# A change to a kernel

A Trainium2 kernel in Tile. Each change is traced through the code before it is run; then its result is given, and at the end why.

## The inputs

From the reference program:

~~~python
kernel_name = 'mk_gps_d1_gnn_r8_a1f707'
~~~

The reference program's inputs, by name, type and shape:

~~~text
x: float32 [1250, 512]
src: int32 [40000]
dst: int32 [40000]
edge_attr_20: float32 [40000, 20]
edge_attr_3: float32 [40000, 3]
edge_weight: float32 [40000]
L0_gnn_W_in2f_s: float32 [128, 128]
L0_gnn_W_in2f_v: float32 [128, 128]
L0_gnn_Wf1: float32 [20, 128]
L0_gnn_bf1: float32 [128]
L0_gnn_Wf2: float32 [128, 768]
L0_gnn_bf2: float32 [768]
L0_gnn_W1_s: float32 [256, 128]
L0_gnn_W1_v: float32 [256, 128]
L0_gnn_W2_s: float32 [128, 128]
L0_gnn_W2_v: float32 [128, 128]
L0_mix_Wq: float32 [512, 512]
L0_mix_bq: float32 [512]
L0_mix_Wk: float32 [512, 512]
L0_mix_bk: float32 [512]
L0_mix_Wv: float32 [512, 512]
L0_mix_bv: float32 [512]
L0_mix_Wo: float32 [512, 512]
L0_mix_bo: float32 [512]
L0_mix_gamma: float32 [512]
L0_mix_beta: float32 [512]
L0_ffn_router_w: float32 [8, 512]
L0_ffn_w_gate: float32 [8, 512, 1024]
L0_ffn_w_up: float32 [8, 512, 1024]
L0_ffn_w_down: float32 [8, 1024, 512]
~~~

## The kernel

This version passes the check below. Parts that the changes do not touch are left out, as marked.

~~~python
import math
from contextlib import ExitStack
import concourse.bass as bass
import concourse.tile as tile
from concourse import mybir
from concourse.masks import make_identity
from concourse.ap import dram_disjoint_views
from concourse._compat import with_exitstack
F32 = mybir.dt.float32
F32R = mybir.dt.float32r
BF16 = mybir.dt.bfloat16
F16 = mybir.dt.float16
# ... lines 13 to 16 left out
PSUM = bass.MemoryType.PSUM
DRAM = bass.MemoryType.DRAM
P = 128
N = 1250
D = 512
C = 128
E = 40000
NT = (N + P - 1) // P
NCH = (E + P - 1) // P
GC = 4
GL = 8
LE = GL * P
NG = (E + LE - 1) // LE
WN = 42
# ... lines 31 to 51 left out
def gps_layer(ctx: ExitStack, tc: tile.TileContext, a, out):
    nc = tc.nc
    V, S, T, G = nc.vector, nc.scalar, nc.tensor, nc.gpsimd
    consts = ctx.enter_context(tc.tile_pool(name="consts", bufs=1))
    dram = ctx.enter_context(tc.tile_pool(name="dram", bufs=1, space=DRAM))
    def row_bcast(pool, name, width):
        t = pool.tile([P, width], F32, name=name + "_b")
# ... lines 59 to 62 left out
    S.preload_act_table_set("natural_log_exp_and_others")
# ... lines 64 to 66 left out
    G.iota(jp, pattern=[[1, P]], base=0, channel_multiplier=-1)
    lower = consts.tile([P, P], F32, name="lower")
    V.tensor_scalar(lower, jp, 0.0, None, op0=OP.is_lt)
    trash_i = consts.tile([P, 1], I32, name="trash_i")
    G.iota(trash_i, pattern=[[0, 1]], base=N, channel_multiplier=1)
# ... lines 72 to 78 left out
    V.tensor_scalar(trash1, trash, 1.0, None, op0=OP.add)
    num_i = consts.tile([P, P], I32, name="num_i")
    G.iota(num_i, pattern=[[1, P]], base=0, channel_multiplier=0)
    num = consts.tile([P, P], F32, name="num")
    V.tensor_copy(num, num_i)
    before = consts.tile([P, P], BF16, name="before")
    V.tensor_scalar(before, jp, 0.0, None, op0=OP.is_gt)
# ... lines 86 to 88 left out
    G.iota(first_i, pattern=[[SB * P, NE]], base=0, channel_multiplier=0)
# ... lines 90 to 92 left out
    G.iota(e_i, pattern=[[-1, NE]], base=NE, channel_multiplier=0)
# ... lines 94 to 102 left out
    rel_d = dram.tile([NG, LE], BF16, name="rel_d")
    to_d = dram.tile([P, NCH], F16, name="to_d")
    yb_d = dram.tile([9, NCH * P], BF16, name="yb_d")
    def rsqrt(pool, r, v, width, n=P):
        y = pool.tile([P, width], F32, name="rs_y")
        S.activation(y[:n], v, AF.Ln)
        S.activation(y[:n], y[:n], AF.Exp, scale=-0.5)
# ... lines 110 to 114 left out
    def norm_stats(pool, src):
        mv = pool.tile([P, NT, 2], F32, name="mv")
        V.memset(mv, 1.0)
        for t in range(NT):
            n = rows(t)
            st = pool.tile([P, 6], F32, name="bnst", bufs=3)
            V.bn_stats(st[:n], src[:n, t, :])
# ... lines 122 to 127 left out
    def normed(dst, src, mv, r, t):
        n = rows(t)
        V.tensor_scalar(dst, src, mv[:n, t, 0:1], r[:n, t:t + 1],
                        op0=OP.subtract, op1=OP.mult)
    def softplus_shifted(pool, dst, src, n, w, bias=None, scale=1.0):
        b = 0.0 if bias is None else bias
        u = pool.tile([P, w], F32, name="sp_u")
        S.activation(u[:, :n], src, AF.Abs, bias=b, scale=scale)
        S.activation(u[:, :n], u[:, :n], AF.Exp, scale=-1.0)
        S.activation(u[:, :n], u[:, :n], AF.Ln, bias=one, scale=1.0)
        r = pool.tile([P, w], F32, name="sp_r")
        if bias is None:
            V.tensor_scalar(r[:, :n], src, scale, 0.0, op0=OP.mult, op1=OP.max)
        else:
            V.tensor_scalar(r[:, :n], src, bias, 0.0, op0=OP.add, op1=OP.max)
        return lambda: V.scalar_tensor_tensor(dst, u[:, :n], -LOG2, r[:, :n],
                                              op0=OP.add, op1=OP.add)
    ep = ExitStack()
    epool = ep.enter_context(tc.tile_pool(name="epool", bufs=1))
    ry0 = epool.tile([P, NCH], F32, name="ry0")
    yc = epool.tile([P, NCH, 3], F32, name="yc")
    to_f = epool.tile([P, NCH], F32, name="to_f")
    row_i = epool.tile([P, NCH], I32, name="row_i")
    jb_i = epool.tile([1, NG], I32, name="jb_i")
    bad_i = epool.tile([1, 1], I32, name="bad_i")
    p2s = ExitStack()
    k2 = {}
    def edge_constants():
        p2 = p2s.enter_context(tc.tile_pool(name="p2", bufs=1, side="right"))
        k2['w1r'] = w1r = p2.tile([96, C], F32, name="w1r")
# ... lines 158 to 165 left out
        k2['w1s'] = w1s = p2.tile([96, C], F32R, name="w1s")
        V.tensor_copy(w1s, w1r)
        V.tensor_sub(w1s[64:96], w1r[64:96], w1s[64:96].bitcast(F32))
        k2['stack'] = stack = []
        for k in range(3):
            st = p2.tile([96, LE], F32R, name=f"st{k}")
            V.memset(st.bitcast(F32), 1.0)
            stack.append(st)
            yield
        k2['w2r'] = w2r = p2.tile([P, 4 * C], F32, name="w2r")
# ... lines 176 to 178 left out
        k2['w2s'] = w2s = p2.tile([P, 2, 4 * C], F32R, name="w2s")
# ... lines 180 to 182 left out
        k2['b2r'] = b2r = p2.tile([64, 4 * C], F32, name="b2r")
# ... lines 184 to 188 left out
        k2['b2s'] = b2s = p2.tile([64, 4 * C], F32R, name="b2s")
        V.tensor_copy(b2s, b2r)
        V.tensor_sub(b2s[32:64], b2r[32:64], b2s[32:64].bitcast(F32))
        k2['half'] = half = p2.tile([P, 1], F32, name="half")
        V.memset(half, 0.5)
        wn_i = p2.tile([P, 1], I32, name="wn_i")
        k2['win_no'] = win_no = p2.tile([P, 1], F32, name="win_no")
        nc.sync.dma_start(wn_i, a["win_no"])
        yield
        yield
        V.tensor_copy(win_no, wn_i)
        sel_f = p2.tile([9, 3, WN], F32, name="sel_f")
        k2['sel'] = sel = p2.tile([9, 3, WN], BF16, name="sel")
        nc.sync.dma_start(sel_f, a["sel"].rearrange("k (i n) -> k i n", i=3))
        yield
# ... lines 204 to 222 stand in the diff
        w_in = p1.tile([P, 2, 2, C], F32R, name="w_in")
        wk, wv = (p1.tile([P, 2, 4, D], F32R, name=k) for k in ("wk", "wv"))
        kv = p1.tile([P, 4, P], F32, name="kv")
        nil = p1.tile([1, 2 * (P + 2)], F32R, name="nil")
        vts = [p1.tile([P, 4, P + 2], F32, name=f"vt{k}") for k in range(2)]
        pkv = [ps1kv.tile([P, 2, P + 2], F32, name=f"pkv{k}") for k in range(2)]
        bad = p1.tile([P, 2], F32, name="bad")
        ZW = MW // 8
        zero = p1.tile([P, ZW], F32, name="zero")
        def zero_sums(k):
            nc.sync.dma_start(
                sums[k * P:(k + 1) * P, :].rearrange("p (j c) -> p j c", j=8),
# ... lines 235 to 246 stand in the diff
            V.memset(nil.bitcast(F32), 0.0)
            for vt in vts:
                V.memset(vt[:, :, P:], 1.0)
# ... lines 250 to 255 stand in the diff
            k = 0
            for l, r_ in PASSES:
                for j in range(4):
                    k += 1
                    T.matmul(ps[:n], lhs[:, l, j, :n], rhs[:, r_, j, :], start=False, stop=(k == 12))
        def blocks(k):
            if k == "Wo":
                return [a[k][j * P:(j + 1) * P, :] for j in range(4)]
            v = a[k][C:D, :].rearrange("(c i) f -> i c f", i=3)
            return [a[k][0:C, :]] + [v[i] for i in range(3)]
        def split_weights(parts, eng):
            raws = {}
            todo = [(dst, j, src) for dst, k in parts for j, src in enumerate(blocks(k))]
            for i in range(0, len(todo) + 2, 2):
                for k in (i, i + 1):
                    if k < len(todo):
                        raws[k] = p1w.tile([P, D], F32, name="w_raw", bufs=4)
                        nc.sync.dma_start(raws[k], todo[k][2])
                yield
                for k in (i - 2, i - 1):
                    if 0 <= k < len(todo):
                        dst, j, _ = todo[k]
                        raw = raws.pop(k)
                        S.copy(dst[:, 0, j, :], raw)
                        eng.tensor_sub(dst[:, 1, j, :], raw, dst[:, 0, j, :].bitcast(F32))
        def small_weights():
            w_raw = p1w.tile([P, 2, C], F32, name="w_in_raw", bufs=1)
            nc.sync.dma_start(w_raw[:, 0, :], a["W_in2f_s"])
            nc.sync.dma_start(w_raw[:, 1, :], a["W_in2f_v"])
            pb = top.enter_context(tc.tile_pool(name="pb", bufs=1, side="right"))
            b_raw = pb.tile([P, 2, D], F32, name="b_raw")
            G.memset(b_raw, 0.0)
            for b, k in enumerate(("bk", "bv", "bq", "bo")):
                for o in (0, 32):
                    o += 64 * (b // 2)
                    nc.sync.dma_start(b_raw[o:o + 1, b % 2, :],
                                      a[k].rearrange("(o d) -> o d", o=1))
            ones = pb.tile([P, P], F32, name="ones")
            V.memset(ones, 1.0)
            V.tensor_copy(ones_r, ones)
            yield
            yield
            S.copy(w_in[:, 0], w_raw)
            G.tensor_sub(w_in[:, 1], w_raw, w_in[:, 0].bitcast(F32))
            G.tensor_copy(bias_r, b_raw)
            for o in (32, 96):
                G.tensor_sub(bias_r[o:o + 32], b_raw[o:o + 32], bias_r[o:o + 32].bitcast(F32))
            top.close()
            yield
            for w, k in ((gamma_b, "gamma"), (beta_b, "beta")):
                nc.sync.dma_start(w, bass.AP(tensor=a[k].tensor, offset=a[k].offset,
                                             ap=[[0, P], [1, D]]))
            yield
            with tc.tile_pool(name="pf", bufs=2, side="right") as pf:
                feats = features(pf)
                for _ in directions():
                    next(feats, None)
                    yield
                for _ in feats:
                    yield
            ready.append(True)
        def norm_steps(src, dst, n, k):
            bn = p1w.tile([P, 6], F32, name=k + "bn")
            mv1 = p1w.tile([P, 2], F32, name=k + "mv")
            V.bn_stats(bn[:n], src)
            V.bn_aggr(mv1[:n], bn[:n])
            ve, r1, y, h = (p1w.tile([P, 1], F32, name=k + v) for v in ("ve", "r1", "y", "h"))
            V.tensor_scalar(ve[:n], mv1[:n, 1:2], LN_EPS, None, op0=OP.add)
            S.activation(y[:n], ve[:n], AF.Ln)
            S.activation(y[:n], y[:n], AF.Exp, scale=-0.5)
# ... lines 326 to 330 left out
            V.tensor_scalar(dst, src, mv1[:n, 0:1], r1[:n], op0=OP.subtract, op1=OP.mult)
            yield
        def load_x(t):
            xin = p1w.tile([P, D], F32, name="xin", bufs=3)
            nc.sync.dma_start(xin[:rows(t)], a["x"][t * P:t * P + rows(t), :])
            return xin
        def by_feature(t, got):
            n = rows(t)
            zT = p1w.tile([P, 2, 4, P], F32R, name="zT", bufs=4)
            ps = ps1.tile([P, 4, P], F32, name="ps")
# ... lines 341 to 349 left out
            got.append(zT)
        def elu1(dst, ps, n):
            e = p1w.tile([P, D], F32, name="elu_e")
# ... lines 353 to 357 left out
        def node(t):
            n = rows(t)
            xin = load_x(t)
            yield
            yield
            yield from norm_steps(xin[:n], x[:n, t, :], n, "x")
            got = []
            yield from by_feature(t, got)
            zT, = got
            pk = ps1k.tile([P, D], F32, name="pk")
            product(pk, n, zT, wk, 0)
            yield
            pv = ps1k.tile([P, D], F32, name="pk")
            product(pv, n, zT, wv, 1)
            kb = p1w.tile([P, D], F32, name="kb", bufs=4)
            yield from elu1(kb[:n], pk, n)
            vt = vts[t % 2]
            S.copy(vt[:n, :, :P], pv[:n].rearrange("p (j c) -> p j c", j=4))
            pt = ps1.tile([P, 4, C], F32, name="ps")
            for j in range(4):
                for k, (l, r_) in enumerate(PASSES):
                    T.matmul(pt[:n, j, :], zT[:, l, j, :n], w_in[:, r_, min(j, 1), :],
                             start=(k == 0), stop=(k == 2))
            yield
            for j in range(4):
                T.matmul(pkv[j // 2][:, j % 2, :], kb[:n, j * P:(j + 1) * P], vt[:n, j, :],
                         start=False, stop=(t == NT - 1 and j % 2 == 1))
            tb = p1w.tile([P, D], F32, name="tb")
            S.activation(tb[:n], pt[:n].rearrange("p j c -> p (j c)"), AF.Copy,
                         scale=1.0 / math.sqrt(C))
            yield
            nc.sync.dma_start(table[t * P:t * P + n, :], tb[:n])
            for l in range(3):
                t3 = p1w.tile([P, D], BF16, name="t3", bufs=3)
                S.copy(t3[:n], tb[:n])
                yield
                nc.sync.dma_start(tab3[l, t * P:t * P + n, :], t3[:n])
                if l < 2:
                    G.tensor_sub(tb[:n], tb[:n], t3[:n])
                    yield
        def values_out():
            for j in range(4):
                for h in range(2):
                    b = slice(64 * h, 64 * h + 64)
# ... lines 402 to 411 stand in the diff
                T.transpose(pkt[:, j, :], kv[:, j, :], ident)
            yield
            kvt = p1.tile([P, 4, P], F32, name="kvt")
            S.copy(kvt, pkt)
            yield
# ... lines 417 to 430 stand in the diff
            yield from by_feature(t, got)
            zT, = got
            pq = ps1k.tile([P, D], F32, name="pk")
            product(pq, n, zT, wq, 2)
            yield
# ... lines 436 to 445 stand in the diff
            pt = transposed()
            yield
            qT = p1w.tile([P, 4, P], F32, name="qT")
            S.copy(qT[:, :, :n], pt[:, :, :n])
            yield
            pden = ps1.tile([P, NH], F32, name="ps")
            for j in range(4):
                T.matmul(pden[:n, 2 * j:2 * j + 2], qT[:, j, :n], ksum[:, j, :],
                         start=True, stop=True)
            yield
            den = p1w.tile([P, NH], F32, name="den")
            V.tensor_scalar(den[:n], pden[:n], 1e-6, None, op0=OP.max)
            V.reciprocal(den[:n], den[:n])
            V.tensor_mul(q[:n], q[:n], den[:n, :, None].to_broadcast([n, NH, 64]))
            yield
            xin = load_x(t)
            pt = transposed()
            yield
            qT = p1w.tile([P, 2, 4, P], F32R, name="zT", bufs=4)
            S.copy(qT[:, 0, :, :n], pt[:, :, :n])
            yield
# ... lines 467 to 477 stand in the diff
            yield from norm_steps(y[:n], y[:n], n, "y")
            G.tensor_mul(y[:n], y[:n], gamma_b[:n])
            yield
            G.tensor_add(x[:n, t, :], xin[:n], y[:n])
        pos = p1.tile([P, 2], F16, name="pos")
        cnt = p1.tile([P, NCH, 4], F32, name="cnt")
        CB = P // 2
        pcs = ps1c.tile([P, 2, CB, 4], F32, name="pcs")
        QC = 10
        ids_of, eqs = {}, {}
        def counted(k):
            for j0, j1, lo, hi in ((0, 2, 0, NCH), (2, 3, 0, NCH - 1), (3, 4, 2, NCH)):
                u0, u1 = max(lo, k * CB), min(hi, (k + 1) * CB)
                S.copy(cnt[:, u0:u1, j0:j1], pcs[:, k % 2, u0 - k * CB:u1 - k * CB, j0:j1])
        def load_ids(q):
            lo, hi = max(q - 1, 0), min(q + QC + 2, NCH)
            ids = ptw.tile([P, (QC + 3) * P], F16, name="ids", bufs=3)
            nc.sync.dma_start(ids[:, :(hi - lo) * P],
                              bass.AP(tensor=to_d.tensor, offset=to_d.offset + lo * P,
                                      ap=[[0, P], [1, (hi - lo) * P]]))
            ids_of[q] = ids
        def compare(d):
# ... lines 500 to 502 left out
            eq = ptw.tile([P, 4, P], F16, name="eq", bufs=2 * EQ)
            V.tensor_scalar(eq[:, :a1 - a0, :].rearrange("p c e -> p (c e)"),
                            ids_of[q][:, (a0 - lo) * P:(a1 - lo) * P],
                            to_f[:, d:d + 1], None, op0=OP.is_equal)
# ... lines 507 to 518 left out
        def same_targets():
# ... lines 520 to 526 left out
            done = 0
            for d in range(0, NCH, EQ):
                for k in range(d, min(d + EQ, NCH)):
                    compare(k)
                for k in range(done, d):
                    count(k)
                done = d
                yield
            for k in range(done, NCH):
# ... lines 536 to 540 left out
            while not ready:
                yield
            yield from targets()
        def targets():
            pt_ = top.enter_context(tc.tile_pool(name="pt", bufs=1, side="right"))
# ... lines 546 to 561 left out
            pm = ps1.tile([P, NCH], F32, name="ps")
            T.matmul(pm, before, many, start=True, stop=True)
            pt = ps1.tile([P, NCH], F32, name="ps")
            T.matmul(pt, ones_b, many, start=True, stop=True)
            yield
            run = [pt_.tile([P, NCH], F32, name=f"run{k}") for k in range(2)]
            V.tensor_copy(run[0], pt)
            k, d = 0, 1
            while d < NCH:
# ... lines 571 to 574 left out
            slot = pt_.tile([P, NCH], F32, name="slot")
            V.tensor_sub(slot, run[k], pt)
            V.tensor_add(slot, slot, pm)
            yield
            mx = pt_.tile([P, 1], F32, name="mx")
            V.tensor_scalar(mx, run[k][:, NCH - 1:], OV + 0.5, None, op0=OP.is_gt)
            bsum = pt_.tile([P, 1], F32, name="bsum")
            V.tensor_add(bsum, bad[:, 0:1], bad[:, 1:2])
            V.tensor_add(bsum, bsum, mx)
            bb = pt_.tile([P, 1], BF16, name="bb")
            V.tensor_copy(bb, bsum)
            pb = ps1.tile([P, 1], F32, name="ps")
# ... lines 587 to 593 left out
            V.tensor_add(own, to_f, base[:, 0])
# ... lines 595 to 609 left out
            top.close()
            yield from edge_constants()
        def directions():
            pd = top.enter_context(tc.tile_pool(name="pd", bufs=1, side="right"))
# ... lines 614 to 653 left out
            top.close()
            pd = top.enter_context(tc.tile_pool(name="pd", bufs=1, side="right"))
            fg_i = pd.tile([NG, LE], I32, name="fg_i")
# ... lines 657 to 660 left out
            fg = pd.tile([NG, LE], F32, name="fg")
            V.tensor_copy(fg, fg_i)
            yield
            jb = pd.tile([NG, 1], F32, name="jb")
# ... lines 665 to 668 left out
            rel = pd.tile([NG, LE], BF16, name="rel")
# ... lines 670 to 675 left out
            V.tensor_reduce(bad[:NG, 0:1], fg, AX.X, OP.max)
            yield
            V.tensor_reduce(bad[:NG, 1:2], fg, AX.X, OP.min)
# ... lines 679 to 683 left out
            jb_r = p1.tile([1, NG], I32, name="jb_r")
            nc.sync.dma_start(jb_r, a["from_g"][:, 0:1].rearrange("g o -> o g"))
            yield
            jb_f = p1.tile([1, NG], F32, name="jb_f")
# ... lines 688 to 693 left out
            top.close()
# ... lines 695 to 698 left out
        def features(pfp):
            fs = {}
            for q in range(FP + 2):
                if q >= 2:
                    cols = slice((q - 2) * FW, (q - 1) * FW)
                    nc.sync.dma_start(flat[1][:, cols], fs[q - 2][1].bitcast(F32))
                    nc.sync.dma_start(flat[2][:, cols], fs[q - 2][2].bitcast(F32))
                if q < FP:
                    fs[q] = [pfp.tile([P, FW], F32 if k == "fr" else F32R, name=k)
                             for k in ("fr", "fh", "fl")]
                    nc.sync.dma_start(fs[q][0], flat[0][:, q * FW:(q + 1) * FW])
                if 1 <= q <= FP:
                    fr, fh, fl = fs[q - 1]
                    S.copy(fh, fr)
# ... lines 713 to 726 stand in the diff
            for _ in range(k):
                advance()
                at_round[0] += 1
                if at_round[0] > ZF and (at_round[0] % 2 == 0 or at_round[0] > ZS):
# ... lines 731 to 737 stand in the diff
        jobs.append(same_targets())
        for t in range(2, NT):
            jobs.insert(t, node(t))
# ... lines 741 to 763 stand in the diff
        pyb = {}
        groups, hidden, hots, filt, took, dotp = {}, {}, {}, {}, {}, {}
        def load_group(g):
            lo = g * LE
            w = min(LE, NCH * P - lo)
            st = stack[g % 3]
            for o, d in ((0, f_hi), (32, f_lo), (64, f_hi)):
                nc.sync.dma_start(st[o:o + RBF, :w].bitcast(F32), d[:, lo:lo + w])
            rb = p2w.tile([W3, LE], BF16, name="rb", bufs=3)
            nc.sync.dma_start(rb[:, :w], bass.AP(tensor=rel_d.tensor, offset=rel_d.offset + lo,
                                                 ap=[[0, W3], [1, w]]))
            yr = p2w.tile([9, LE], BF16, name="yr", bufs=3)
            nc.sync.dma_start(yr[:, :w], yb_d[:, lo:lo + w])
            j = nc.values_load(jb_i[0:1, g:g + 1], engines=[mybir.EngineType.SP],
                               min_val=0, max_val=N - WN,
                               skip_runtime_bounds_check_because="it is clamped to that above")
            t3 = p2w.tile([W3, D], BF16, name="t3", bufs=3)
            tv = p2w.tile([W3, C], F32, name="tv", bufs=3)
            for k in range(3):
                nc.sync.dma_start(t3[k * WN:(k + 1) * WN, :], tab3[k, bass.ds(j, WN), :])
                nc.sync.dma_start(tv[k * WN:(k + 1) * WN, :],
                                  table[bass.ds(j, WN), (k + 1) * C:(k + 2) * C])
            groups[g] = (st, rb, yr, t3, tv)
        def hots_start(g):
            _, rb, _, _, _ = groups[g]
            w = min(LE, NCH * P - g * LE)
            ha = p2w.tile([W3, LE], BF16, name="ha")
            V.tensor_scalar(ha[:, :w], rb[:, :w], win_no[:W3], None, op0=OP.is_equal)
            hb = p2w.tile([W3, LE], F32, name="hb")
            hots[g] = (ha, hb)
        def half_w(hg):
            return min(GC * P, NCH * P - hg * GC * P)
        def hots_y(hg):
            g, o = hg // 2, (hg % 2) * GC * P
            w = half_w(hg)
            ha, hb = hots[g]
            yr = groups[g][2]
            py = ps2.tile([P, GC * P], F32, name="ph", bufs=1)
            T.matmul(py[:W3, :w], sel.rearrange("k i n -> k (i n)"), yr[:, o:o + w],
                     start=True, stop=True)
            pyb[hg] = py
        def hots_b(hg):
            g, o = hg // 2, (hg % 2) * GC * P
            w = half_w(hg)
            ha, hb = hots[g]
            V.tensor_mul(hb[:, o:o + w], ha[:, o:o + w], pyb.pop(hg)[:W3, :w])
        def hidden_units(hg):
            st, o = groups[hg // 2][0], (hg % 2) * GC * P
            w = half_w(hg)
            ph = ps2.tile([P, GC * P], F32, name="ph", bufs=1)
            T.matmul(ph[:, :w], w1s, st[:, o:o + w], start=True, stop=True)
            u = p2w.tile([P, GC * P], F32, name="u")
            S.activation(u[:, :w], ph[:, :w], AF.Abs)
            yield
            h = p2w.tile([P, GC * P], F32, name="h")
            V.tensor_scalar(h[:, :w], ph[:, :w], 0.0, None, op0=OP.max)
            S.activation(u[:, :w], u[:, :w], AF.Exp, scale=-1.0)
            yield
            S.activation(u[:, :w], u[:, :w], AF.Ln, bias=half, scale=0.5)
            yield
            G.tensor_add(h[:, :w], h[:, :w], u[:, :w])
            yield
            yield
            hs = p2w.tile([P, 2, GC * P], F32R, name="hs", bufs=4)
            S.copy(hs[:, 0, :w], h[:, :w])
            yield
            V.tensor_sub(hs[:, 1, :w], h[:, :w], hs[:, 0, :w].bitcast(F32))
            hidden[hg] = hs
        def products(c):
            hg, k = divmod(c, GC)
            g = hg // 2
            cols = slice(k * P, (k + 1) * P)
            eo = slice((c % GL) * P, (c % GL + 1) * P)
            pw = ps2.tile([P, 4, C], F32, name="pw")
            hs = hidden[hg]
            pwf = pw.rearrange("p j f -> p (j f)")
            T.matmul(pwf, ones_r[0:64], b2s, start=True, stop=False)
            for x_, y_ in ((1, 0), (0, 1), (0, 0)):
                T.matmul(pwf, hs[:, x_, cols], w2s[:, y_], start=False, stop=(x_ + y_ == 0))
            filt[c] = pw
            pg = ps2.tile([P, 4, C], F32, name="pg")
            _, _, _, t3, tv = groups[g]
            ha, hb = hots[g]
            T.matmul(pg.rearrange("p j f -> p (j f)"), ha[:, eo], t3, start=True, stop=True)
            took[c] = pg
        def dots(hg, k):
            c = hg * GC + k
            if c >= NCH:
                return
            if k == 0:
                dotp[hg] = ps2.tile([P, GC, C], F32, name="pd")
            eo = slice((c % GL) * P, (c % GL + 1) * P)
            T.matmul(dotp[hg][:, k, :], hots[hg // 2][1][:, eo], groups[hg // 2][4],
                     start=True, stop=True)
        scaled, whole = {}, {}
        def scale(c):
            w = p2w.tile([P, 4, C], F32, name="w", bufs=3)
            S.activation(w, filt.pop(c), AF.Copy, scale=ry0[:, c:c + 1])
            scaled[c] = w
        def messages(c):
            w, pg, pd = scaled.pop(c), took.pop(c), dotp[c // GC]
            m = p2w.tile([P, 9 * C + 16], F32, name="m", bufs=5)
            mb = m[:, :9 * C].rearrange("p (j f) -> p j f", j=9)
            G.tensor_copy(m[:, 9 * C:], to_f[:, c:c + 1].to_broadcast([P, 16]))
            V.tensor_mul(mb[:, 0:2, :], pg[:, 0:1, :].to_broadcast([P, 2, C]), w[:, 0:2, :])
            V.tensor_mul(mb[:, 6:9, :], pg[:, 1:4, :], w[:, 3:4, :].to_broadcast([P, 3, C]))
            V.tensor_mul(mb[:, 2, :], pd[:, c % GC, :], w[:, 2, :])
            V.tensor_scalar(mb[:, 3, :], mb[:, 0, :], yc[:, c, 0:1], None, op0=OP.mult)
            whole[c] = m
        def added(c):
            m = whole.pop(c)
            mb = m[:, :9 * C].rearrange("p (j f) -> p j f", j=9)
            for i in (1, 2):
                S.activation(mb[:, 3 + i, :], mb[:, 0, :], AF.Copy, scale=yc[:, c, i:i + 1])
            G.indirect_dma_start(
                out=sum_views[c % 3][:, :],
# ... lines 880 to 925 stand in the diff
            px = ps2.tile([P, P], F32, name="ph", bufs=1)
            idb = pl.tile([P, P], F32, name="idb")
            V.tensor_copy(idb, idc.to_broadcast([P, P]))
            T.transpose(px, idb, ident)
            same = pl.tile([P, P], F32, name="same")
            V.tensor_scalar(same, px, idc, None, op0=OP.is_equal)
            scr = pl.tile([P, P], F32, name="scr")
            cn = pl.tile([P, 1], F32, name="cn")
            V.scalar_tensor_tensor(scr, px, idc, lower, op0=OP.is_equal, op1=OP.mult, accum_out=cn)
            off = pl.tile([P, 1], F32, name="off")
            V.tensor_sub(off, trash, idc)
            V.scalar_tensor_tensor(off, cn, 0.5, off, op0=OP.is_gt, op1=OP.mult)
            ri = pl.tile([P, 1], I32, name="ri")
            V.scalar_tensor_tensor(ri, off, float(k * R1), idc, op0=OP.add, op1=OP.add)
            acc = pl.tile([P, MW], F32, name="acc")
            V.memset(acc[:, 8 * C:], 0.0)
            for hf in range(2):
                pa = ps2.tile([P, 4 * C], F32, name="pw")
                T.matmul(pa, same, o[:, hf * 512:(hf + 1) * 512], start=True, stop=True)
                S.copy(acc[:, hf * 512:(hf + 1) * 512], pa)
            G.indirect_dma_start(out=dst[:, :],
                                 out_offset=bass.IndirectOffsetOnAxis(ap=ri[:, 0:1], axis=0),
                                 in_=acc, in_offset=None, compute_op=OP.add)
        with tc.manual_schedule():
            late = []
            for b in range(OV // P):
                o = pl.tile([P, MW], F32, name="o", bufs=OV // P)
                nc.sync.dma_start(o, sums[RO + b * P:RO + (b + 1) * P, :])
                late.append(o)
# ... lines 955 to 959 left out
        with tc.If(bad_v > 0):
# ... lines 961 to 968 left out
            with tc.For_i(0, NCH, 1) as c:
# ... lines 970 to 977 left out
                V.tensor_copy(tk, to_f[:, bass.ds(c, 1)])
                ph = ps2.tile([P, P], F32, name="ph", bufs=1)
# ... lines 980 to 982 left out
                S.activation(u, u, AF.Exp, scale=-1.0)
                S.activation(u, u, AF.Ln, bias=half, scale=0.5)
                V.scalar_tensor_tensor(h, ph, 0.0, u, op0=OP.max, op1=OP.add)
                pw = ps2.tile([P, 4, C], F32, name="pw")
# ... lines 987 to 989 left out
                S.activation(w, pw, AF.Copy, scale=rk)
                g = pl.tile([P, 4, C], F32, name="g_s")
                G.indirect_dma_start(out=g.rearrange("p j f -> p (j f)"), out_offset=None,
# ... lines 993 to 1007 left out
        p2x.close()
    ep.close()
    with tc.tile_pool(name="p3", bufs=1) as p3, \
            tc.tile_pool(name="p3w", bufs=2) as p3w, \
            tc.tile_pool(name="ps3", bufs=8, space=PSUM) as ps3:
# ... lines 1013 to 1019 left out
        for t in range(NT):
# ... lines 1021 to 1029 left out
            for hf in range(2):
                pt = ps3.tile([P, 4, P], F32, name="ps")
                for j in range(4):
                    T.transpose(pt[:, j, :n], s0[:n, 4 * hf + j, :], ident[:n, :n])
                (S.copy if hf else V.tensor_copy)(sT[:, 4 * hf:4 * hf + 4, :n], pt[:, :, :n])
# ... lines 1035 to 1041 left out
            softplus_shifted(p3w, h[:, 0, :n], p1t[:, 0, :n], n, P, scale=i1)()
# ... lines 1043 to 1050 left out
    with tc.tile_pool(name="p4", bufs=1) as p4, \
            tc.tile_pool(name="p4w", bufs=2) as p4w, \
            tc.tile_pool(name="ps4", bufs=8, space=PSUM) as ps4:
# ... lines 1054 to 1061 left out
        for t in range(NT):
# ... lines 1063 to 1067 left out
            pt = ps4.tile([P, 4, P], F32, name="ps")
            for j in range(4):
                T.transpose(pt[:, j, :n], z[:n, j * P:(j + 1) * P], ident[:n, :n])
            zT = p4w.tile([P, 4, P], F32, name="zT")
            S.copy(zT[:, :, :n], pt[:, :, :n])
# ... lines 1073 to 1080 left out
        G.iota(dmy_i, pattern=[[P, NT]], base=1, channel_multiplier=1)
# ... lines 1082 to 1084 left out
        V.tensor_scalar(valid, tok, float(N), None, op0=OP.is_le)
        oh = p4.tile([P, 2, NT, NE], F32, name="oh")
        def best(l, k):
            top = p4.tile([P, NT], F32, name=f"top{k}")
            V.tensor_reduce(top, l, AX.X, OP.max)
            eq = p4.tile(shape, F32, name=f"eq{k}")
            V.tensor_tensor(eq, l, top[:, :, None].to_broadcast(shape), OP.is_equal)
            V.tensor_mul(eq, eq, rank)
            first = p4.tile([P, NT], F32, name=f"first{k}")
            V.tensor_reduce(first, eq, AX.X, OP.max)
            V.tensor_tensor(oh[:, k], rank, first[:, :, None].to_broadcast(shape), OP.is_equal)
            return top
# ... lines 1097 to 1112 left out
        T.matmul(pos, before, mb, start=True, stop=False)
# ... lines 1114 to 1117 left out
        slots = p4.tile(shape, F32, name="slots")
# ... lines 1119 to 1122 left out
        slot = p4.tile([P, 2, NT], F32, name="slot")
# ... lines 1124 to 1128 left out
        V.tensor_scalar(si, si, 7, None, op0=OP.arith_shift_right)
# ... lines 1130 to 1135 left out
        with tc.tile_pool(name="p4t", bufs=1) as p4t:
# ... lines 1137 to 1146 left out
            for k in range(2):
                V.tensor_mul(id_blk[:, k * NT:(k + 1) * NT], at_blk[:, k],
                             idv[:, :, None].to_broadcast([P, NT, NS]))
                G.tensor_mul(at_blk[:, k], at_blk[:, k],
# ... lines 1151 to 1165 left out
        V.tensor_scalar(off, ids, 0.0, trash1, op0=OP.is_equal, op1=OP.mult)
        ida = p4.tile([P, NS], I32, name="ida")
        V.scalar_tensor_tensor(ida, ids, -1.0, off, op0=OP.add, op1=OP.add)
        def gather_rows(dst, idx):
            G.indirect_dma_start(out=dst, out_offset=None, in_=zd[:, :],
                                 in_offset=bass.IndirectOffsetOnAxis(ap=idx, axis=0))
        def add_rows(src, idx):
            G.indirect_dma_start(out=out, out_offset=bass.IndirectOffsetOnAxis(ap=idx, axis=0),
                                 in_=src, in_offset=None, compute_op=OP.add)
        with tc.tile_pool(name="p5w", bufs=10) as p5w, \
                tc.tile_pool(name="p5r", bufs=3) as p5r, \
                tc.tile_pool(name="p5", bufs=1) as p5, \
                tc.tile_pool(name="p5x", bufs=2) as p5x:
            def piece(src):
                raw = p5r.tile([P, src.shape[1] * src.shape[2]], F32, name="raw")
                nc.sync.dma_start(raw.rearrange("p (j f) -> p j f", j=src.shape[1]), src)
# ... lines 1182 to 1184 left out
                return hl.rearrange("p h (j f) -> p h j f", j=src.shape[1])
            PASSES = ((1, 0), (0, 1), (0, 0))
            CAP = NB * P
            for e in range(NE):
                xT = p5x.tile([P, 2, 4, CAP], F32R, name="xT")
                for b in range(NB):
# ... lines 1191 to 1193 left out
                    pt = ps4.tile([P, 4, P], F32, name="ps")
                    for j in range(4):
                        T.transpose(pt[:, j, :], xg[:, j * P:(j + 1) * P], ident)
                    cols = slice(b * P, (b + 1) * P)
                    S.copy(xT[:, 0, :, cols], pt)
                    V.tensor_sub(xT[:, 1, :, cols], pt, xT[:, 0, :, cols].bitcast(F32))
                act = p5.tile([P, 2, 8, CAP], F32R, name="act")
                for c in range(4):
# ... lines 1202 to 1204 left out
                    for h in range(2):
                        q = 2 * c + h
                        hs = slice(h * P, (h + 1) * P)
                        pg, pu = (ps4.tile([P, 512], F32, name="ps") for _ in range(2))
# ... lines 1209 to 1222 left out
                for b in range(NB):
# ... lines 1224 to 1233 left out
                    S.activation(y, py, AF.Copy, scale=wts[:, s:s + 1])
# ... lines 1235 to 1241 left out
        mx = p4.tile([1, 1], F32, name="mx")
        V.tensor_reduce(mx, nbf, AX.X, OP.max)
        V.tensor_copy(nbi[:, NE:], mx)
        most = nc.values_load(nbi[0:1, NE:NE + 1], min_val=0, max_val=SB)
        with tc.If(most > NB), tc.tile_pool(name="p6", bufs=1) as p6:
            for e in range(NE):
                nb = nc.values_load(nbi[0:1, e:e + 1], min_val=0, max_val=SB)
                with tc.For_i(NB, nb, 1) as b:
# ... lines 1250 to 1259 left out
                    pt = ps4.tile([P, 4, P], F32, name="ps")
                    for j in range(4):
                        T.transpose(pt[:, j, :], xg[:, j * P:(j + 1) * P], ident)
                    xT = p6.tile([P, 4, P], F32, name="xT")
                    S.copy(xT, pt)
                    act = p6.tile([P, 8, P], F32, name="act")
                    for q in range(8):
                        hs = slice(q * P, (q + 1) * P)
                        pg, pu = (ps4.tile([P, P], F32, name="ps") for _ in range(2))
# ... lines 1269 to 1279 left out
def kernel(**inputs):
# ... lines 1281 to 1295 left out
    src, dst = i["src"], i["dst"]
    to = np.concatenate([src, np.arange(N + P - (NCH * P - E), N + P, dtype=src.dtype)])
    group, chunk = np.arange(3 * WN), np.arange(NCH)
    arrays = {
        "x": i["x"],
        "from_g": np.pad(dst, (0, NG * LE - E), mode="edge").reshape(NG, LE),
# ... lines 1302 to 1320 left out
    for k in ("Wq", "Wk", "Wv", "Wo", "bq", "bk", "bv", "bo", "gamma", "beta"):
# ... lines 1322 to 1333 left out
~~~

## The check

Each version is built for the chip and then run in the instruction-level simulator with its race detector on. The run must end, and the outputs must be finite and agree with the reference within bounds. A version can fail by a data race, a semaphore race, a deadlock, NaN or inf, wrong values, a read of memory that it has not written, or a refusal by the build. The simulator fills memory that was never written with NaN and refuses most reads of bytes that still belong to an earlier tile. Tile gives a tile its slot at its first write; tiles of one tag take their slots in the order in which the code first writes them, while other ready work may be reordered; a deadlock over slots is found when the kernel is built.

## Change 1, to the kernel above

~~~diff
--- before.py
+++ after.py
@@ -204,19 +204,26 @@
         yield
         V.tensor_copy(sel, sel_f)
         yield
+        k2["done"] = True
     ones_r = epool.tile([P, P], F32R, name="ones_r")
     PASSES = ((1, 0), (0, 1), (0, 0))
-    with tc.tile_pool(name="p1", bufs=1) as p1, \
-            tc.tile_pool(name="p1w", bufs=2) as p1w, \
-            tc.tile_pool(name="ptw", bufs=2) as ptw, \
-            tc.tile_pool(name="ps1", bufs=3, space=PSUM) as ps1, \
-            tc.tile_pool(name="ps1k", bufs=2, space=PSUM) as ps1k, \
-            tc.tile_pool(name="ps1c", bufs=1, space=PSUM) as ps1c, \
-            ExitStack() as top, ExitStack() as kvx, \
-            tc.manual_schedule():
+    p1x, psx, p1wx, mx = (ExitStack() for _ in range(4))
+    p1w = p1wx.enter_context(tc.tile_pool(name="p1w", bufs=2, side="right"))
+    p1 = p1x.enter_context(tc.tile_pool(name="p1", bufs=1))
+    ptw = p1x.enter_context(tc.tile_pool(name="ptw", bufs=2))
+    ps1 = psx.enter_context(tc.tile_pool(name="ps1", bufs=3, space=PSUM))
+    ps1k = psx.enter_context(tc.tile_pool(name="ps1k", bufs=2, space=PSUM))
+    ps1c = psx.enter_context(tc.tile_pool(name="ps1c", bufs=1, space=PSUM))
+    mx.enter_context(tc.manual_schedule())
+    jobs = []
+    def advance():
+        done = [j for j in jobs if next(j, j) is j]
+        for j in done:
+            jobs.remove(j)
+    with ExitStack() as top, ExitStack() as kvx:
         tc.keep_in_program_order(S.preload_act_table_set("natural_log_exp_and_others"))
         ps1kv = kvx.enter_context(tc.tile_pool(name="ps1kv", bufs=1, space=PSUM))
-        gamma_b, beta_b = (p1.tile([P, D], F32, name=k + "_b") for k in ("gamma", "beta"))
+        gamma_b, beta_b = (p1w.tile([P, D], F32, name=k + "_b", bufs=1) for k in ("gamma", "beta"))
         kvo = p1.tile([P, 2, 4, D], F32R, name="kvo")
         ksum = p1.tile([P, 4, 2], F32, name="ksum")
         bias_r = p1.tile([P, 2, D], F32R, name="bias_r")
@@ -235,12 +242,9 @@
                 zero[:, None, :].to_broadcast([P, 8, ZW]))
         def start():
             to_i = p1.tile([P, 2, NCH], I32, name="to_i")
+            yield
             nc.sync.dma_start(to_i[:, 1], a["to_n"])
             nc.sync.dma_start(to_i[:, 0], a["to_pc"])
-            to_h = p1.tile([P, NCH], F16, name="to_h")
-            V.tensor_copy(to_h, to_i[:, 1])
-            nc.sync.dma_start(to_d, to_h)
-            V.tensor_copy(to_f, to_i[:, 0])
             G.memset(zero, 0.0)
             G.memset(kv, 0.0)
             G.memset(ksum, 0.0)
@@ -250,6 +254,13 @@
             for k in range(2):
                 T.matmul(pkv[k].rearrange("p j c -> p (j c)"), nil[:, :P], nil,
                          start=True, stop=False)
+            yield
+            yield
+            to_h = p1.tile([P, NCH], F16, name="to_h")
+            V.tensor_copy(to_h, to_i[:, 1])
+            V.tensor_copy(to_f, to_i[:, 0])
+            yield
+            nc.sync.dma_start(to_d, to_h)
         def product(ps, n, lhs, rhs, b):
             h = slice(64 * (b // 2), 64 * (b // 2) + 64)
             T.matmul(ps[:n], ones_r[h, :n], bias_r[h, b % 2, :], start=True, stop=False)
@@ -402,10 +413,10 @@
                     (V.tensor_copy, S.copy)[h](kv[b, j, b], pkv[j // 2][b, j % 2, b])
                     (V.tensor_copy, S.copy)[h](ksum[b, j, h:h + 1], pkv[j // 2][b, j % 2, P:P + 1])
             kvx.close()
-            ws = []
-            for j in range(2):
-                ws.append(p1w.tile([P, D], F32, name="w_raw", bufs=4))
-                nc.sync.dma_start(ws[j], blocks("Wo")[j])
+            pqs.append(psx.enter_context(tc.tile_pool(name="psq", bufs=2, space=PSUM)))
+            ws = [p1w.tile([P, D], F32, name="w_raw", bufs=4) for _ in range(4)]
+            for w, src in zip(ws, blocks("Wo")):
+                nc.sync.dma_start(w, src)
             yield
             pkt = ps1.tile([P, 4, P], F32, name="ps")
             for j in range(4):
@@ -417,14 +428,9 @@
             for j in range(4):
                 po = ps1.tile([P, D], F32, name="ps")
                 T.matmul(po, kvt[:, j, :], ws[j], start=True, stop=True)
-                yield
                 S.copy(kvo[:, 0, j, :], po)
-                if j < 2:
-                    ws.append(p1w.tile([P, D], F32, name="w_raw", bufs=4))
-                    nc.sync.dma_start(ws[j + 2], blocks("Wo")[j + 2])
-                yield
                 V.tensor_sub(kvo[:, 1, j, :], po, kvo[:, 0, j, :].bitcast(F32))
-            yield
+            pqs.append(None)
         def queries(t):
             n = rows(t)
             got = []
@@ -436,10 +442,10 @@
             qf = p1w.tile([P, D], F32, name="kb", bufs=4)
             q = qf.rearrange("p (h d) -> p h d", h=NH)
             yield from elu1(qf[:n], pq, n)
-            while t > 0 and not attending:
+            while not pqs:
                 yield
             def transposed():
-                pt = psq.tile([P, 4, P], F32, name="pt")
+                pt = pqs[0].tile([P, 4, P], F32, name="pt")
                 for j in range(4):
                     T.transpose(pt[:, j, :n], qf[:n, j * P:(j + 1) * P], ident[:n, :n])
                 return pt
@@ -467,11 +473,14 @@
             V.tensor_sub(qT[:, 1, :, :n], pt[:, :, :n], qT[:, 0, :, :n].bitcast(F32))
             G.tensor_add(xin[:n], xin[:n], beta_b[:n])
             yield
+            while len(pqs) < 2:
+                yield
             po = ps1k.tile([P, D], F32, name="pk")
             product(po, n, qT, kvo, 3)
             yield
             y = p1w.tile([P, D], F32, name="tb")
             S.copy(y[:n], po[:n])
+            out_of_psum.append(t)
             yield
             G.tensor_add(y[:n], y[:n], x[:n, t, :])
             yield
@@ -713,14 +722,7 @@
                     G.tensor_sub(fl, fr, fh.bitcast(F32))
                 yield
         EQ, ZF, ZS = 6, 1, 50
-        R0 = 1
-        jobs = []
-        start()
-        attending, ready = [], []
-        def advance():
-            done = [j for j in jobs if next(j, j) is j]
-            for j in done:
-                jobs.remove(j)
+        ready, pqs, out_of_psum = [], [], []
         zeros = iter(range(RS // P))
         at_round = [0]
         def rounds(k):
@@ -731,7 +733,7 @@
                     z = next(zeros, None)
                     if z is not None:
                         zero_sums(z)
-        jobs += [node(0), small_weights(), split_weights([(wk, "Wk"), (wv, "Wv")], V)]
+        jobs += [node(0), split_weights([(wk, "Wk"), (wv, "Wv")], V), start(), small_weights()]
         rounds(3)
         jobs += [node(1)]
         rounds(3)
@@ -741,23 +743,25 @@
             rounds(3)
         rounds(6)
         wq = p1.tile([P, 2, 4, D], F32R, name="wk")
-        jobs.append(split_weights([(wq, "Wq")], G))
-        rounds(6)
+        jobs += [split_weights([(wq, "Wq")], G), queries(0)]
+        rounds(3)
+        jobs.append(queries(1))
+        rounds(1)
         jobs.append(values_out())
-        rounds(2)
-        with tc.tile_pool(name="psq", bufs=2, space=PSUM) as psq:
-            for t in range(NT):
-                jobs.append(queries(t))
-                rounds(3)
-                if t == 2:
-                    attending.append(True)
-            while jobs:
-                rounds(1)
-            for z in zeros:
-                zero_sums(z)
+        while len(pqs) < 2:
+            rounds(1)
+        for t in range(2, NT):
+            jobs.append(queries(t))
+            rounds(3)
+        while len(out_of_psum) < NT or "done" not in k2:
+            rounds(1)
+        for z in zeros:
+            zero_sums(z)
     w1r, w1s, w2r, w2s, b2r, b2s, half, win_no, sel, stack = (
         k2[k] for k in ("w1r", "w1s", "w2r", "w2s", "b2r", "b2s", "half", "win_no", "sel", "stack"))
-    with p2s, tc.tile_pool(name="ps2", bufs=2, space=PSUM) as ps2:
+    psx.close()
+    p1x.close()
+    with p1wx, p2s, tc.tile_pool(name="ps2", bufs=2, space=PSUM) as ps2:
         p2x = ExitStack()
         p2w = p2x.enter_context(tc.tile_pool(name="p2w", bufs=2))
         W3 = 3 * WN
@@ -880,46 +884,47 @@
                 out_offset=bass.IndirectOffsetOnAxis(ap=row_i[:, c:c + 1], axis=0),
                 in_=m[:, C:], in_offset=None, compute_op=OP.add)
         NHG = (NCH + GC - 1) // GC
-        with tc.manual_schedule():
-            tc.keep_in_program_order(
-                S.preload_act_table_set("natural_log_exp_and_others"))
-            load_group(0)
-            load_group(1)
-            hots_start(0)
-            for hg in range(2):
-                hots_y(hg)
-                hots_b(hg)
-            first = [hidden_units(hg) for hg in range(2)]
-            while first:
-                first = [f for f in first if next(f, f) is not f]
-            for _ in hidden_units(2):
-                pass
-            for k in range(GC):
-                dots(0, k)
-            products(0)
-            scale(0)
-            running = []
-            for c in range(NCH):
-                hg, k = divmod(c, GC)
-                if c % GL == 0 and c // GL + 2 < NG:
-                    load_group(c // GL + 2)
-                if c + 1 < NCH:
-                    products(c + 1)
-                    scale(c + 1)
-                dots(hg + 1, k)
-                messages(c)
-                if c > 0:
-                    added(c - 1)
-                if k == 0 and hg + 3 < NHG:
-                    running.append(hidden_units(hg + 3))
-                running = [r for r in running if next(r, r) is not r]
-                if k == 0 and hg % 2 == 0 and hg // 2 + 1 < NG:
-                    hots_start(hg // 2 + 1)
-                if k == 2 and hg + 2 < NHG:
-                    hots_y(hg + 2)
-                if k == 3 and hg + 2 < NHG:
-                    hots_b(hg + 2)
-            added(NCH - 1)
+        load_group(0)
+        load_group(1)
+        hots_start(0)
+        for hg in range(2):
+            hots_y(hg)
+            hots_b(hg)
+        first = [hidden_units(hg) for hg in range(2)]
+        while first:
+            first = [f for f in first if next(f, f) is not f]
+            advance()
+        for _ in hidden_units(2):
+            advance()
+        for k in range(GC):
+            dots(0, k)
+        products(0)
+        scale(0)
+        while jobs:
+            advance()
+        running = []
+        for c in range(NCH):
+            hg, k = divmod(c, GC)
+            if c % GL == 0 and c // GL + 2 < NG:
+                load_group(c // GL + 2)
+            if c + 1 < NCH:
+                products(c + 1)
+                scale(c + 1)
+            dots(hg + 1, k)
+            messages(c)
+            if c > 0:
+                added(c - 1)
+            if k == 0 and hg + 3 < NHG:
+                running.append(hidden_units(hg + 3))
+            running = [r for r in running if next(r, r) is not r]
+            if k == 0 and hg % 2 == 0 and hg // 2 + 1 < NG:
+                hots_start(hg // 2 + 1)
+            if k == 2 and hg + 2 < NHG:
+                hots_y(hg + 2)
+            if k == 3 and hg + 2 < NHG:
+                hots_b(hg + 2)
+        added(NCH - 1)
+        mx.close()
         p2x.close()
         pl = p2x.enter_context(tc.tile_pool(name="pl", bufs=2))
         def add_first(o, idc, k, dst):
~~~

### Trace

1. Hunks in order.
 - (a) `edge_constants` ends by setting `k2["done"]`.
 - (b) Pools become `ExitStack`s. `p1w` moves to the right side. `manual_schedule` is held in `mx`. `jobs` and `advance` move up. `gamma_b` and `beta_b` go to `p1w` with one buffer.
 - (c) `start` becomes a generator, and `to_h`, `to_f`, `to_d` are filled later.
 - (d) `values_out` opens `psq` in `psx`, loads all four `Wo` blocks into `w_raw`, and drops its inner yields.
 - (e) `queries` waits on `pqs` and appends to `out_of_psum`.
 - (f) Job order and round counts change.
 - (g) `psx` and `p1x` close before phase 2. `p1wx` closes with it.
 - (h) Phase 2 loses its own schedule block and preload, and calls `advance()`.

2. `start` timing. The list is `[node(0), split_weights, start, small_weights]`.
 - Round 1 only names `to_i`.
 - Round 2 issues the two loads, `G.memset(zero, 0.0)`, the `nil` and `vts` memsets and the opening `pkv` matmuls.
 - Round 4 writes `to_h` and `to_f`. Round 5 issues `dma_start(to_d, to_h)`.
 - Does `zero_sums` read `zero` too soon? `rounds` calls `advance()` first and then needs `at_round[0] > ZF` with an even count, so the first call follows round 2's advance. It closes there.
 - `same_targets` is appended after six rounds, so its first step is round 7. `to_d` (round 5) and `to_f` (round 4) come earlier in program order.

3. `node(0)` against these writes. It has two plain yields and at least one in `norm_steps`, so its `by_feature` starts in round 4 or later. `bias_r` and `w_in` are written in round 3 and `ones_r` in round 1. `split_weights` over 8 blocks copies `wk` in rounds 3 and 4 and `wv` in rounds 5 and 6. It now stands earlier in the list than before, with the same trip numbers, so `wk` and `wv` keep their rounds. Both `start` and the split are gone by the end of round 6, so `jobs.insert(t, node(t))` meets the same list, `[node(0), small_weights, node(1), same_targets]`.

4. Does `values_out` read `pkv` before node 9 has accumulated into it?
 - Nodes 2 to 9 start in rounds 7, 10, ..., 28. `rounds(6)` ends at 36 and 3+1 more end at 40. `values_out` first runs in round 41, behind node 9 in the list, at node 9's step 14.
 - The `pkv` matmul is step 1+2+Ny+By+1+Ey+1, where Ny, By and Ey are the yields of `norm_steps`, `by_feature` and `elu1`. Parts of all three are left out.
 - The shape seen in `queries` (transpose, yield, copy, yield, subtract, yield) suggests By=3. Ny=2 and Ey=2 fit the lengths left out. That makes step 12, round 39, a slack of two rounds. This rests partly on unseen lines.

5. Is `wq` complete before `product(pq, n, zT, wq, 2)` of `queries(0)`?
 - The split of four blocks starts in round 37. It loads in 37 and 38, copies blocks 0 and 1 in 39, and copies 2 and 3 in 40.
 - `queries(0)` also starts in 37, and its product is step By+1. With By=3 that is round 40, and the split stands first in the list, so the writes precede the read. With By=2 it would read blocks 2 and 3 unwritten. Nine lines left out of `by_feature` fit three stages with a yield each. This is the tightest order in the change.
 - `wq` takes the slot of `wk` at its first write in round 39. Node 9's `wk` product is near step 8, round 35, so no reader is stranded.

6. PSUM banks. `ps1` has 3, `ps1k` 2, `ps1c` 1 (2·64·4·4 = 2048 B) and `ps1kv` 2, total 8. `kvx.close()` precedes the entry of `psq` (2), total 8 again. `psq` is last in `psx`, so closing is last-in first-out.

7. Slots of `ps1` around `values_out`.
 - Round 42 writes `pkt`, round 43 copies it, and round 44 runs four `po` in one step. Each `po` has both readers (`S.copy`, `V.tensor_sub`) before the next matmul in program order, so its slot frees.
 - `queries(0)` has its first `psq` tile near round 43 and `pden` near 45. `queries(1)` starts in round 40 and is through `by_feature` by 43. No holder waits on a later instruction.
 - `w_raw`: four `Wo` tiles in four slots, the Wq raws being consumed by round 40.
 - Could `targets()`, holding `pm` and `pt` over rounds, now collide with queries? It needs `same_targets` past 313/6, about 53 rounds from round 7, so round 60 or so at the earliest, unchanged. Queries 2 to 9 now start in 45 to 66, where the old ones ended their starts at 72, so the overlap shrinks. Spacings are 3, 5, 3, 3, never denser.

8. Does `product(po, n, qT, kvo, 3)` see `kvo`? `while len(pqs) < 2: yield` holds it until `pqs.append(None)`, which follows the last `V.tensor_sub(kvo...)`.

9. Tails after the pools close. The loop stops only when ten tiles have issued `S.copy(y[:n], po[:n])` and `"done"` is set, so `same_targets`, the last user of `pcs` and `ptw`, is through. A tail then uses `y`, `xin`, `norm_steps` tiles and `gamma_b`, all in `p1w`, and `x`, which outlives the phase. `beta_b` was read earlier. `zero_sums` is drained before `p1x.close()`, and Tile's release orders those DMAs before reuse of `zero`. The functions' locals hide the phase-2 name `k`, and none of these functions reads `c` or `first` from outside. `mx` is rebound only in `p4`, after `mx.close()`, and the `mx` in `targets` is local.

10. Space in phase 2, where `p1w` (about 60 KB) now stays beside `p2` and `p2w`. The passing code already held `p1`, `ptw`, `p1w` and `p2` together.
 - `p2w`: 6144+6144+3072+1536+4096+8192+4096+4096+16384+6144+23360 = 83264 B.
 - It replaces `p1` and `ptw`. `kvo` 16384, `wk`/`wv` 32768, `bias_r` 4096, `w_in` 2048, `kv` and `kvt` 4096, `vts` 4160, `cnt` 5008, `to_i` and `to_h` 3130 and `nil` 1040 make 72730. `ids` 9984 and `eq` 12288 bring it to 95002 B.
 - The new peak is therefore below one that already fits. On the right side `p2` lies above `p1w`, and `with p1wx, p2s` closes `p2` first.

11. Removed preload. Phase 1 and phase 2 use Ln, Exp, Abs and Copy, all under `natural_log_exp_and_others`. By the Trainium skill's ScalarE page a function missing from the active set gives silent wrong data, which a load placed by the compiler before the activation normally prevents, and no other set is named between. `mx` spans the opening of `ps2` and `p2w`, and it also spans the closing of `psx` and `p1x`, opened before it. The printed lines show no rule against that. `p2` already crossed the end of a schedule block.

12. Weighing. No printed line gives a certain fault. The riskiest new access is the read of `wq` by `queries(0)` in round 40, closed by the list order `[split_weights([(wq, "Wq")], G), queries(0)]` if `by_feature` yields three times. Next is `values_out` two rounds behind node 9. The forecast is a pass, with the remaining risk in those unseen yields and in slot order.

Verdict before the run: it passes the check (chance of passing: 77 in 100).

### Result

The version passed the check.

## Why change 1 passed

A near version deadlocked:

~~~text
DeadlockException: Deadlock detected!
Tile xin_3311 (needed by I-3312, InstDMACopy from kernel.py::346) is waiting for a slot of tag 'xin' (without tag= or offset=, a tile's tag is its name) of pool 'p1w' (bufs=3); all of that tag's slots are held by xin_2774, xin_2933, xin_3120.
Tile tb_3367 (needed by I-3368, InstTensorCopy from kernel.py::488) is waiting for a slot of tag 'tb' (without tag= or offset=, a tile's tag is its name) of pool 'p1w' (bufs=2); all of that tag's slots are held by tb_3164, tb_3166.
[cut]
~~~

From that version to this one:

~~~diff
--- before.py
+++ after.py
@@ -415,8 +415,7 @@
             kvx.close()
             pqs.append(psx.enter_context(tc.tile_pool(name="psq", bufs=2, space=PSUM)))
-            ws = []
-            for j in range(2):
-                ws.append(p1w.tile([P, D], F32, name="w_raw", bufs=4))
-                nc.sync.dma_start(ws[j], blocks("Wo")[j])
+            ws = [p1w.tile([P, D], F32, name="w_raw", bufs=4) for _ in range(4)]
+            for w, src in zip(ws, blocks("Wo")):
+                nc.sync.dma_start(w, src)
             yield
             pkt = ps1.tile([P, 4, P], F32, name="ps")
@@ -430,10 +429,5 @@
                 po = ps1.tile([P, D], F32, name="ps")
                 T.matmul(po, kvt[:, j, :], ws[j], start=True, stop=True)
-                yield
                 S.copy(kvo[:, 0, j, :], po)
-                if j < 2:
-                    ws.append(p1w.tile([P, D], F32, name="w_raw", bufs=4))
-                    nc.sync.dma_start(ws[j + 2], blocks("Wo")[j + 2])
-                yield
                 V.tensor_sub(kvo[:, 1, j, :], po, kvo[:, 0, j, :].bitcast(F32))
             pqs.append(None)
@@ -755,5 +749,6 @@
         rounds(1)
         jobs.append(values_out())
-        rounds(2)
+        while len(pqs) < 2:
+            rounds(1)
         for t in range(2, NT):
             jobs.append(queries(t))
~~~

The easiest break was slots in `p1w`. `xin` (`bufs=3`) is loaded before `while len(pqs) < 2: yield` and read last by the closing `G.tensor_add(x[:n, t, :], xin[:n], y[:n])`. `y` is a `tb` tile (two slots) with the same last reader.

In the near version `values_out` yielded twice per `po`, and `rounds(2)` let further queries start. Taking three yields in `by_feature` and two each in `elu1` and `norm_steps` (partly left out), `pqs.append(None)` falls in round 52. Queries 0 and 1 then both copy `y` in round 54, which fits the adjacent names `tb_3164`, `tb_3166`. Query 0 ends in round 59, but query 3 loads a fourth `xin` in 56 (likely `xin_3311`) and query 2 needs a third `tb` in 57 (likely `tb_3367`).

Here the four `po` run in one step, done in round 44, and `while len(pqs) < 2: rounds(1)` holds query 2 until 45. Query 0 passes its gate in 50 unparked and ends in 56; query 3 loads in 58. At most three `xin` and two `tb` are live. The rule comes from the message and the code: a slot's last reader must not stand in its engine's issued order behind work that waits for the slot's next writer.

On a chip. No chip run of this version is shown, and a pass in the simulator leaves that open.

The trace in hindsight. The forecast was right. The nearest to the real risk is step 7, with "Spacings are 3, 5, 3, 3, never denser", but it applies this only to the `ps1` tiles of `targets()` and the queries. It looks at `ps1`, `psq` and `w_raw`, and never counts `xin` or `tb`. Step 8 treats the `len(pqs)` gate only as ordering for `kvo`, not as a place where a query parks while holding `xin`. Steps 4 and 5 rest on left-out yields. The pass settles that `pkv` and `wq` are ready in time in the simulator, and that the space of step 10 and the block nesting of step 11 are accepted by the build. The passing version has no second fault that the trace named.

To carry over. When software-pipelined jobs gain a wait or start earlier under a manual schedule, count for each rotating tag how many jobs hold a tile across the wait until its last reader. Compare that count with `bufs` at the round when the next job first writes the tag.
